# A change to a kernel

A Trainium2 kernel in Tile. Each change is traced through the code before it is run; then its result is given, and at the end why.

## The inputs

From the reference program:

~~~python
kernel_name = 'mk_xattn_ffn_d1_seqx_r4_6fd75a'
~~~

The reference program's inputs, by name, type and shape:

~~~text
x: float32 [1, 2048, 256]
ctx_1024: float32 [1, 1601, 256]
mask_BxS2_bk0: bool [1, 1601]
L0_xattn_ln_x_g: float32 [256]
L0_xattn_ln_x_b: float32 [256]
L0_xattn_ln_l_g: float32 [256]
L0_xattn_ln_l_b: float32 [256]
L0_xattn_q_gamma: float32 [64]
L0_xattn_k_gamma: float32 [64]
L0_xattn_W_q: float32 [256, 256]
L0_xattn_W_kv: float32 [256, 512]
L0_xattn_W_out: float32 [256, 256]
L0_xattn_b_out: float32 [256]
L0_ffn_w1: float32 [1024, 256]
L0_ffn_conv_w: float32 [1024, 1, 3]
L0_ffn_conv_b: float32 [1024]
L0_ffn_w2: float32 [256, 1024]
~~~

## The kernel

This version passes the check below. Parts that the changes do not touch are left out, as marked.

~~~python
import math
from contextlib import ExitStack
import concourse.bass as bass
import concourse.tile as tile
from concourse import mybir
from concourse.bass import ts
from concourse.masks import make_identity
from concourse._compat import with_exitstack
F32 = mybir.dt.float32
BF16 = mybir.dt.bfloat16
I32 = mybir.dt.int32
U8 = mybir.dt.uint8
AF = mybir.ActivationFunctionType
ALU = mybir.AluOpType
AX = mybir.AxisListType
PSUM = bass.MemoryType.PSUM
P = 128
FMAX = 3.4028234663852886e38
MAGIC = 12582912.0
LN_EPS = 1e-5
LAG = 30.0
RMS_EPS = 1e-8
QUANT_EPS = 1e-5
# ... lines 24 to 46 left out
):
    nc = tc.nc
    _, NL, D = x.shape
    NX = latent_ctx.shape[1]
    DH = q_gamma.shape[0]
    H = D // DH
    NPAIR = H * DH // P
    ND = D // P
    HID = w1.shape[0]
    NH = HID // P
    NQB = NL // P
    G = 256
    QPG = G // P
    NG = NL // G
    QW = 512
    NU = NL // QW
    NSUB = QW // P
    assert QW == 512 and NSUB * D == NPAIR * QW
    assert D == 256 and NPAIR == 2 and NL % 512 == 0
    x_t = x.rearrange("o (n p) d -> p (o n) d", p=P)
    out_t = out.rearrange("o (n p) d -> p (o n) d", p=P)
    NCB = (NX + P - 1) // P
    NLB = NL // P
    NKB = NCB + NLB
    NK = NKB * P
    const = ctx.enter_context(tc.tile_pool(name="const", bufs=1))
    sm = ctx.enter_context(tc.tile_pool(name="sm", bufs=4))
    ident = const.tile([P, P], F32, name="ident")
    make_identity(nc, ident)
    ident16 = const.tile([P, P], BF16, name="ident16")
    nc.vector.tensor_copy(ident16, ident)
    ones = const.tile([P, P], F32, name="ones")
    nc.gpsimd.memset(ones, 1.0)
    ones16 = const.tile([P, P], BF16, name="ones16")
    nc.vector.memset(ones16, 1.0)
    neg_half = const.tile([P, 2 * H], F32, name="neg_half")
    nc.gpsimd.memset(neg_half, -0.5)
    def inverse_root(x, floor, op, rows, shape, gpsimd=nc.gpsimd):
        gpsimd.tensor_scalar(x, x, floor, None, op)
        e = neg_half[:rows, : shape[-1]] if len(shape) == 1 else neg_half[
            :rows, : shape[0] * shape[1]
        ].rearrange("p (a b) -> p a b", a=shape[0])
        gpsimd.tensor_tensor(x, x, e, ALU.pow)
    wo_sb = const.tile([P, ND, D], F32, name="wo_sb")
    bo_sb = const.tile([P, D], F32, name="bo_sb")
    w1T = const.tile([P, ND, HID], BF16, name="w1T")
    w2T = const.tile([P, NH, D], BF16, name="w2T")
    cw_sb = const.tile([P, NH, 3], F32, name="cw_sb")
    cb_sb = const.tile([P, NH], F32, name="cb_sb")
    w_mean = const.tile([P, 2], F32, name="w_mean")
    maskc = const.tile([P, NCB], F32, name="maskc")
    OFF = 16
    xq_all = const.tile([P, ND, NL + 2 * OFF], BF16, name="xq_all")
    units1 = const.tile([P, NQB], F32, name="units1")
    for edge in (OFF - 1, OFF + NL):
        nc.gpsimd.memset(xq_all[:, :, edge : edge + 1], 0.0)
    q_un = [const.tile([P, NPAIR * QW], F32, name=f"q_un{g}") for g in range(NU)]
    qT = [t.rearrange("p (j q) -> p j q", j=NPAIR) for t in q_un]
    x1 = [q_un[qb // NSUB].rearrange("p (s d) -> p s d", d=D)[:, qb % NSUB, :] for qb in range(NQB)]
    NC = QW // 32
    sel = const.tile([P, NC], F32, name="sel")
# ... lines 108 to 110 left out
    second = const.tile([P, 1], F32, name="second")
    nc.vector.memset(second, 0.0)
    for base in (32, 96):
        nc.vector.memset(second[base : base + 32, :], -1.0)
    att = ExitStack()
    keys = att.enter_context(tc.tile_pool(name="keys", bufs=1))
    kT = keys.tile([P, NPAIR, NK], F32, name="kT")
    v_sb = keys.tile([P, NKB, D], F32, name="v_sb")
    if NX % P:
        nc.gpsimd.memset(kT[:, :, NX : NCB * P], 0.0)
        nc.gpsimd.memset(v_sb[:, NCB - 1, :], 0.0)
    mxp = att.enter_context(tc.tile_pool(name="mxp", bufs=2))
    ps_1 = ctx.enter_context(tc.tile_pool(name="ps_1", bufs=1, space=PSUM))
    ps_b = att.enter_context(tc.tile_pool(name="ps_b", bufs=3, space=PSUM))
    ps_o = att.enter_context(tc.tile_pool(name="ps_o", bufs=1, space=PSUM))
    def big(name):
        return ps_b.tile([P, 2, 512], F32, tag="big", name=name)
    def bank(name, shape, dtype=F32):
        return ps_1.tile(shape, dtype, tag="bank", name=name)
    def halves(hh):
        return slice(hh * DH, (hh + 1) * DH)
    class InOrder:
        def __init__(self, engine):
            self.engine = engine
        def __getattr__(self, name):
            def call(*args, **kwargs):
                return tc.keep_in_program_order(getattr(self.engine, name)(*args, **kwargs))
            return call
    tensor, vector = InOrder(nc.tensor), InOrder(nc.vector)
    scalar, gpsimd = InOrder(nc.scalar), InOrder(nc.gpsimd)
    units = [(g, pr) for g in range(NU) for pr in range(NPAIR)]
    looked = [NCB] if behind is not None else [*range(NCB, NKB), *range(NCB)]
    NLK = len(looked)
    mxs = {}
    if behind is not None:
        lag = const.tile([P, len(units) * NKB], F32, name="lag")
    def raw_scores(u, j, st, start=True, tensor=tensor):
        g, pr = units[u]
        for hh in range(2):
            tensor.matmul(
                st[:, hh, :], kT[halves(hh), pr, ts(j, P)], qT[g][halves(hh), pr, :],
                start=start, stop=True,
            )
    def look(u, n, free=False):
        j = looked[n]
        if n == 0:
            mxs[u] = mxp.tile([P, 2, NC, NLK], F32, tag="mxs", name="mxs")
        st = big("sa")
        raw_scores(u, j, st, tensor=nc.tensor if free else tensor)
        if j < NCB:
            sg = mxp.tile([P, 2, QW], F32, tag="sg", name="sg")
# ... lines 162 to 170 left out
    def column_maxima(u, vector=vector):
        m1 = sm.tile([P, 2 * NC], F32, tag="m1", name="m1", bufs=2)
        vector.tensor_reduce(
            m1, mxs.pop(u).rearrange("p h c j -> p (h c) j"), AX.X, ALU.max
        )
        m4 = sm.tile([P, 4, 2 * NC], F32, tag="m4", name="m4", bufs=2)
        vector.tensor_copy(m4, m1.unsqueeze(1).to_broadcast([P, 4, 2 * NC]))
        return m4
    def transpose_maxima(m4, tensor=tensor):
        tp = bank("tpm", [P, 2, P])
        tensor.transpose(tp[:, 0, :], m4.rearrange("p a b -> p (a b)"), ident)
        return tp
    def row_maxima(tp, vector=vector):
        nm = sm.tile([P, 32], F32, tag="nm", name="nm", bufs=2)
        hi = sm.tile([P, 32], BF16, tag="hi", name="hi", bufs=2)
        for dst in (hi, nm):
            vector.tensor_reduce(
                dst, tp[:, 0, :].rearrange("p (a i) -> p i a", a=4), AX.X, ALU.max,
                negate=True,
            )
        return tp, nm, hi
    def place_maxima(u, tp, nm, hi, vector=vector):
        val = tp[:, 1, :32]
        vector.scalar_tensor_tensor(val, hi, second, nm, ALU.mult, ALU.add)
        rows = sm.tile([P, NC, 32], BF16, tag="rows", name="rows", bufs=2)
        vector.tensor_tensor(
            rows, val.unsqueeze(1).to_broadcast([P, NC, 32]),
            sel.unsqueeze(2).to_broadcast([P, NC, 32]), ALU.mult,
        )
        shifts[u] = rows.rearrange("p c i -> p (c i)")
    with tc.tile_pool(name="pro", bufs=1, side="right") as pro, tc.tile_pool(
        name="pw", bufs=2, side="right"
    ) as pw:
# ... lines 204 to 210 left out
        def load(i):
            latent, t0, nb, rows = groups[i]
            t = pw.tile([P, 4, D], F32, tag="tok", name="tok", bufs=8)
            if latent:
                nc.sync.dma_start(t, x_t[:, t0 // P : t0 // P + 4, :])
            else:
                nc.sync.dma_start(
                    t[:rows, :nb, :],
                    latent_ctx[0, t0 : t0 + nb * rows, :].rearrange("(b p) d -> p b d", p=rows),
                )
            toks[i] = t
        load(0)
        load(1)
        def column(name, src):
            t = pro.tile([P, ND], F32, name=name)
            nc.scalar.dma_start(t, src.rearrange("(c p) -> p c", p=P))
            return t
        def head_column(name, src):
            t = pro.tile([P, 1], F32, name=name)
            for i in range(P // DH):
                nc.scalar.dma_start(t[i * DH : (i + 1) * DH, :], src.rearrange("(d o) -> d o", o=1))
            return t
        lg, lb = column("lg", ln_l_g), column("lb", ln_l_b)
        wkv_sb = pro.tile([P, ND, 2 * D], F32, name="wkv_sb")
        nc.scalar.dma_start(wkv_sb, w_kv.rearrange("(c p) o -> p c o", p=P))
        wq_sb = pro.tile([P, ND, D], F32, name="wq_sb")
# ... lines 237 to 239 left out
        mask8c = pro.tile([P, NCB], U8, name="mask8c")
# ... lines 241 to 251 left out
        def normalize(i):
            latent, _, nb, rows = groups[i]
            t = toks[i]
            st = pw.tile([P, 4, 6], F32, tag="st", name="st")
            mv = pw.tile([P, 4, 2], F32, tag="mv", name="mv")
            rs = pw.tile([P, 4], F32, tag="rs", name="rs")
# ... lines 258 to 273 left out
        def to_features(i):
# ... lines 275 to 278 left out
            feats[i] = pw.tile([P, ND, 512], F32, tag="feat", name="feat")
# ... lines 280 to 291 left out
        def head_norm(src, nb, rows, gamma, dst, then):
            raw = pw.tile([P, 2, D], F32, tag="raw", name="raw", bufs=4)
            sq = pw.tile([P, 2, D], F32, tag="sq", name="sq")
            ss = pw.tile([P, 2, H], F32, tag="ss", name="ss", bufs=4)
# ... lines 296 to 303 left out
            def finish():
                nn = pw.tile([P, 2, D], F32, tag="nn", name="nn")
# ... lines 306 to 310 left out
                tp = ps_o.tile([P, NPAIR, 2 * P], F32, tag="ot", name="tph")
# ... lines 312 to 320 left out
        def project_kv(j, nb, rows, feat, c0):
# ... lines 322 to 332 left out
            )
        def project_q(qb, feat, c0):
            qp = bank("qp", [P, 2, D])
            for b in range(2):
                for c in range(ND):
                    nc.tensor.matmul(
                        qp[:, b, :], feat[:, c, c0 + b * P : c0 + (b + 1) * P], wq_sb[:, c, :],
                        start=(c == 0), stop=(c == ND - 1),
                    )
            g, s = divmod(qb, NSUB)
            head_norm(qp, 2, P, qg, qT[g][:, :, s * P : (s + 2) * P], lambda: None)
        def parts(i):
            latent, t0, nb, rows = groups[i]
            feat = feats.pop(i)
            if latent:
                for b in range(0, nb, 2):
                    yield lambda b=b: project_q(t0 // P + b, feat, b * P)
            for b in range(0, nb, 2):
                n = min(2, nb - b)
                j = t0 // P + b + (NCB if latent else 0)
                yield lambda j=j, n=n, b=b: project_kv(j, n, rows, feat, b * P)
        w_parts = [[], []]
        def fetch_weights():
            for i, w in enumerate((w1, w2)):
                src = w.rearrange("(k a p) d -> p k a d", p=P, k=2)
                for k in range(2):
                    t = pro.tile([P, 4 * D], F32, name=f"w_sb{i}{k}")
                    nc.sync.dma_start(t.rearrange("p (a d) -> p a d", d=w.shape[1]), src[:, k])
                    w_parts[i].append(t)
        def weight_steps(i):
            part = pro.tile([P, 2], F32, name=f"part{i}")
            wr = pro.tile([P, 1], F32, name=f"wr{i}")
            wi = pro.tile([P, NH * D], BF16, name=f"wi{i}")
# ... lines 366 to 390 left out
        def first_maxima():
            for n in range(NLK):
                look(0, n, free=True)
            mx = transpose_maxima(column_maxima(0, nc.vector), nc.tensor)
            place_maxima(0, *row_maxima(mx, nc.vector), nc.vector)
# ... lines 396 to 401 left out
        for i in range(len(groups)):
# ... lines 403 to 406 left out
            for n, part in enumerate(parts(i)):
# ... lines 408 to 414 left out
                if len(later) > 2:
                    later.pop(0)()
            if i == 1 and NLK == 1:
                first_maxima()
        while later:
            later.pop(0)()
        for step in weight_work:
            next(step)
        if NLK > 1:
            first_maxima()
    plan = {}
    FRONT, MID, END = range(3)
    def at(k, call, when):
        plan.setdefault((k, when), []).append(call)
    def quant_scales(amax, n, vector=nc.vector):
        vector.tensor_scalar(amax, amax, QUANT_EPS, None, ALU.max)
        sc = sm.tile([P, QPG], F32, tag="qsc", name="qsc")
        vector.reciprocal(sc[:, :n], amax)
        vector.tensor_scalar(sc[:, :n], sc[:, :n], 127.0, None, ALU.mult)
        return sc
    def product_units(amax, i):
        vector.tensor_scalar(amax, amax, w_mean[:, i : i + 1], 1.0 / 127.0, ALU.mult, ALU.mult)
    def as_rows(cols, n):
        cm = sm.tile([P, QPG, P], F32, tag="cm", name="cm", bufs=2)
        for i in range(n):
            gpsimd.tensor_scalar(cm[:, i, :], ones, cols[:, i : i + 1], None, ALU.mult)
        return cm
    def repeat_rows(tp, cm):
        for i in range(QPG):
            tensor.transpose(tp[:, i, :], cm[:, i, :], ident)
    wk = ctx.enter_context(tc.tile_pool(name="wk", bufs=1, side="right"))
    ptp = ctx.enter_context(tc.tile_pool(name="ptp", bufs=8, side="right"))
    acp = ctx.enter_context(tc.tile_pool(name="acp", bufs=2, side="right"))
    with att:
        def scores(u, j):
            st = big("st")
            rows = shifts[u]
            for hh in range(2):
                tensor.matmul(
                    st[:, hh, :], ones16[halves(hh), :], rows[halves(hh), :],
                    start=True, stop=False,
                )
            raw_scores(u, j, st, start=False)
            return st
        def exponential(u, j, st):
            pt = ptp.tile([P, 2, QW], F32, tag="pt", name="pt")
            i = u * NKB + j
            scalar.activation(
                pt, st, AF.Exp, bias=maskc[:, j : j + 1] if j < NCB else 0.0,
                accum_out=None if behind is None else lag[:, i : i + 1],
            )
            return pt
        def attend(u, j, pt, ot, first, last):
            g, pr = units[u]
            for hh in range(2):
                h = 2 * pr + hh
                tensor.matmul(
                    ot[halves(hh), :], v_sb[:, j, h * DH : (h + 1) * DH], pt[:, hh, :],
                    start=first, stop=last,
                )
        def add_dma(dst, src, first=False):
            if first:
                gpsimd.dma_start(dst, src)
            else:
                gpsimd.dma_start(dst, src, accum_op=ALU.add)
        def add_up(k, b, n, pt, sums):
            acc, acd, acp_ = sums
            if n == 0 or n == 2:
                add_dma(sums[(b + n // 2) % 2], pt, b < 2)
            elif b == 0:
                gpsimd.tensor_copy(acp_, pt)
            else:
                gpsimd.tensor_tensor(acp_, acp_, pt, ALU.add)
        def finish_unit(k, sums, dst):
            box = {}
            acc, acd, acp_ = sums
            def denominators():
                box["dn"] = bank("dn", [P, QW])
                for hh in range(2):
                    tensor.matmul(
                        box["dn"][halves(hh), :], ones[:, :DH], acc[:, hh, :],
                        start=True, stop=True,
                    )
            def divide():
                vector.reciprocal(box["dn"], box["dn"])
                vector.tensor_tensor(dst, dst, box["dn"], ALU.mult)
            at(k + 1, lambda: add_dma(acd, acp_), FRONT)
            at(k + 3, lambda: add_dma(acc, acd), FRONT)
            at(k + 5, denominators, MID)
            at(k + 5, divide, END)
        def finish_block(k, qb, oT, sub):
            box = {}
            def project_out():
                box["po"] = bank("po", [P, D])
                for c in range(ND):
                    tensor.matmul(
                        box["po"], oT[:, c, ts(sub, P)], wo_sb[:, c, :],
                        start=(c == 0), stop=(c == ND - 1),
                    )
            def residual():
                vector.tensor_tensor(x1[qb], box["po"], x1[qb], ALU.add)
                st = sm.tile([P, 6], F32, tag="st3", name="st3")
                box["mv"] = sm.tile([P, 2], F32, tag="mv3", name="mv3")
                vector.bn_stats(st, x1[qb])
                vector.bn_aggr(box["mv"], st)
            def inverse_deviation():
                inverse_root(box["mv"][:, 1:2], LN_EPS, ALU.add, P, (1,), gpsimd)
            def normalize():
                box["y"] = wk.tile([P, D], F32, tag="y", name="y")
                vector.tensor_scalar(
                    box["y"], x1[qb], box["mv"][:, 0:1], box["mv"][:, 1:2], ALU.subtract, ALU.mult
                )
                vector.tensor_reduce(
                    units1[:, qb : qb + 1], box["y"], AX.X, ALU.max, apply_absolute_value=True
                )
                box["sc"] = quant_scales(units1[:, qb : qb + 1], 1, vector)
            def quantize():
                vector.tensor_scalar(box["y"], box["y"], box["sc"][:, 0:1], None, ALU.mult)
                box["yq"] = wk.tile([P, D], BF16, tag="yq", name="yq", bufs=2)
                vector.tensor_scalar(box["yq"], box["y"], MAGIC, -MAGIC, ALU.add, ALU.add)
            def transpose():
                t0 = OFF + qb * P
                for c in range(ND):
                    tc.keep_in_program_order(nc.sync.dma_start(
                        xq_all[:, c, t0 : t0 + P], box["yq"][:, ts(c, P)], transpose=True
                    ))
            def bias():
                gpsimd.tensor_tensor(x1[qb], x1[qb], bo_sb, ALU.add)
            for n, call in (
                (-1, bias), (0, project_out), (0, residual), (1, inverse_deviation), (2, normalize),
                (2, quantize), (2, transpose),
            ):
                at(k + n, call, MID if call is project_out else END)
        assert NKB == 29 and NCB == 13
        beats = [[NCB + i, i] for i in range(NCB)] + [list(range(2 * NCB, NKB))]
        NB = len(beats)
        AHEAD = NCB - 3 if NLK > 1 else 1
        pts = {}
        def unit_beat(k):
            u, b = divmod(k, NB)
            return (u, b, beats[b]) if u < len(units) else (u, b, [])
        for j in beats[0]:
            pts[0, j] = exponential(0, j, scores(0, j))
        oT = mx = ot = sums = None
        for k in range(len(units) * NB):
            u, b, blocks = unit_beat(k)
            v, _, following = unit_beat(k + 1)
            g, pr = units[u]
            ahead = u + 1 < len(units)
            if b == 0:
                if pr == 0:
                    oT = wk.tile([P, NPAIR, QW], F32, tag="oT", name="oT", bufs=2)
                ot = ps_o.tile([P, QW], F32, tag="ot", name="ot")
                sums = [
                    acp.tile([P, 2, QW], F32, tag=t, name=t) for t in ("acc", "acd", "acp")
                ]
            for call in plan.pop((k, FRONT), []):
                call()
            for n, j in enumerate(blocks):
                add_up(k, b, n, pts[u, j], sums)
            for j in following:
                pts[v, j] = exponential(v, j, scores(v, j))
            if ahead:
                for n in range(NLK):
                    if n * AHEAD // NLK == b:
                        look(u + 1, n)
                if b == AHEAD:
                    mx = column_maxima(u + 1)
            for call in plan.pop((k, MID), []):
                call()
            for n, j in enumerate(blocks):
                attend(u, j, pts.pop((u, j)), ot, (b, n) == (0, 0), (b, n) == (NB - 1, 2))
            if b == NB - 1:
                vector.tensor_copy(oT[:, pr, :], ot)
            for call in plan.pop((k, END), []):
                call()
            if ahead and b == AHEAD + 1:
                mx = transpose_maxima(mx)
            if ahead and b == AHEAD + 2:
                place_maxima(u + 1, *row_maxima(mx))
            if b == NB - 1:
                finish_unit(k + 1, sums, oT[:, pr, :])
                if pr == NPAIR - 1:
                    nc.sync.dma_start(
                        q_un[g].rearrange("p (s d) -> p s d", d=D), x_t[:, ts(g, NSUB), :]
                    )
                    for sub in range(NSUB):
                        finish_block(k + 8 + 2 * sub, g * NSUB + sub, oT, sub)
    fp = ctx.enter_context(tc.tile_pool(name="fp", bufs=2))
    ps_h = ctx.enter_context(tc.tile_pool(name="ps_h", bufs=2, space=PSUM))
    ps_f = ctx.enter_context(tc.tile_pool(name="ps_f", bufs=2, space=PSUM))
    ps_y = ctx.enter_context(tc.tile_pool(name="ps_y", bufs=1, space=PSUM))
    ib_all = fp.tile([P, NL + 2], F32, name="ib_all", bufs=1)
    for edge in (0, NL + 1):
        nc.gpsimd.memset(ib_all[:, edge : edge + 1], 0.0)
    NP = NH // 2
    groups_ = [{} for _ in range(NG)]
    chunk = {}
    def small(name):
        return ps_f.tile([P, QPG, P], F32, tag="small", name=name)
    def unit_rows(g):
        cols = units1[:, g * QPG : (g + 1) * QPG]
        product_units(cols, 0)
        groups_[g]["cm"] = as_rows(cols, QPG)
    def unit_spread(g):
        tb = small("tpu")
        repeat_rows(tb, groups_[g].pop("cm"))
        scalar.copy(ib_all[:, 1 + g * G : 1 + (g + 1) * G], tb.rearrange("p i t -> p (i t)"))
    def hidden(s):
        g, c = s // NP, s % NP * 2
        ph = ps_h.tile([P, 2, 512], F32, tag="ph", name="ph")
        for j in range(2):
            for k in range(ND):
                tensor.matmul(
                    ph[:, j, : G + 2], w1T[:, k, ts(c + j, P)],
                    xq_all[:, k, OFF - 1 + g * G : OFF + 1 + g * G + G], start=(k == 0), stop=(k == ND - 1),
                )
        chunk[s] = {"ph": ph}
    def dequantize(s):
        t0 = s // NP * G
        h = fp.tile([P, 2, G + 2], F32, tag="h", name="h", bufs=3)
        vector.tensor_tensor(
            h, chunk[s].pop("ph")[:, :, : G + 2],
            ib_all[:, t0 : t0 + G + 2].unsqueeze(1).to_broadcast([P, 2, G + 2]), ALU.mult,
        )
        chunk[s]["h"] = h
    def taps(s):
        c = s % NP * 2
        h = chunk[s]["h"]
        pre = fp.tile([P, 2, G], F32, tag="pre", name="pre", bufs=3)
        side = fp.tile([P, 3, G], F32, tag="side", name="side", bufs=2)
        for j in range(2):
            scalar.activation(
                pre[:, j, :], h[:, j, 1 : G + 1], AF.Identity,
                bias=cb_sb[:, c + j : c + j + 1], scale=cw_sb[:, c + j, 1:2],
            )
            scalar.activation(side[:, j, :], h[:, j, 0:G], AF.Copy, scale=cw_sb[:, c + j, 0:1])
        scalar.activation(side[:, 2, :], h[:, 1, 2 : G + 2], AF.Copy, scale=cw_sb[:, c + 1, 2:3])
        chunk[s].update(pre=pre, side=side)
    def last_tap(s):
        c = s % NP * 2
        h, pre, side = chunk[s]["h"], chunk[s]["pre"], chunk[s]["side"]
        gpsimd.tensor_tensor(side[:, 1, :], side[:, 1, :], side[:, 2, :], ALU.add)
        vector.scalar_tensor_tensor(
            pre[:, 0, :], h[:, 0, 2 : G + 2], cw_sb[:, c, 2:3], pre[:, 0, :], ALU.mult, ALU.add
        )
        gpsimd.tensor_tensor(pre, pre, side[:, 0:2, :], ALU.add)
    def silu(s):
        g, c = s // NP, s % NP * 2
        if c == 0:
            groups_[g]["t"] = fp.tile([P, G, NH], F32, tag="t", name="t", bufs=3)
        t = groups_[g]["t"][:, :, c : c + 2]
        scalar.activation(t.rearrange("p t c -> p c t"), chunk.pop(s)["pre"], AF.Silu)
    def magnitudes(g):
        b = groups_[g]
        b["m"] = fp.tile([P, G], F32, tag="m", name="m")
        vector.tensor_reduce(b["m"], b["t"], AX.X, ALU.max, apply_absolute_value=True)
    def columns(g):
        b = groups_[g]
        b["tp"] = small("tpa")
        for i in range(QPG):
            tensor.transpose(b["tp"][:, i, :], b["m"][:, ts(i, P)], ident)
    def scales(g):
        b = groups_[g]
        b["unit"] = sm.tile([P, QPG], F32, tag="am2", name="am2")
        vector.tensor_reduce(b["unit"], b.pop("tp"), AX.X, ALU.max)
        sc = quant_scales(b["unit"], QPG, vector)
        b["cm"] = as_rows(sc, QPG)
        product_units(b["unit"], 1)
    def scales_spread(g):
        b = groups_[g]
        b["tb"] = small("tpb")
        repeat_rows(b["tb"], b.pop("cm"))
    def rounding(g, i):
        b = groups_[g]
        part = b["t"][:, ts(i, P), :]
        vector.tensor_tensor(
            part, part, b["tb"][:, i, :].unsqueeze(2).to_broadcast([P, P, NH]), ALU.mult
        )
        if i == 0:
            b["hq"] = fp.tile([P, G, NH], BF16, tag="hq", name="hq")
        vector.tensor_scalar(b["hq"][:, ts(i, P), :], part, MAGIC, -MAGIC, ALU.add, ALU.add)
    def product(g):
        b = groups_[g]
        b["py"] = ps_y.tile([P, QPG, D], F32, tag="py", name="py")
        for i in range(QPG):
            for c in range(NH):
                tensor.matmul(
                    b["py"][:, i, :], b["hq"][:, ts(i, P), c], w2T[:, c, :],
                    start=(c == 0), stop=(c == NH - 1),
                )
    def residual_out(g):
        b = groups_[g]
        for i in range(QPG):
            qb = g * QPG + i
            res = fp.tile([P, D], F32, tag="res", name="res", bufs=3)
            vector.scalar_tensor_tensor(
                res, b["py"][:, i, :], b["unit"][:, i : i + 1], x1[qb], ALU.mult, ALU.add
            )
            nc.sync.dma_start(out_t[:, qb, :], res)
    later_pieces = {
        6: (magnitudes,), 7: (columns, scales),
        8: (scales_spread, lambda g: rounding(g, 0)), 9: (lambda g: rounding(g, 1),),
        10: (product,), 11: (residual_out,),
    }
    last = NG * NP
    def slot(s):
        if s == 0:
            unit_spread(0)
            unit_spread(1)
            hidden(0)
        if 0 <= s - 2 < last:
            silu(s - 2)
        if s < last:
            dequantize(s)
            taps(s)
        if s % NP == 3 and s // NP + 2 < NG:
            unit_rows(s // NP + 2)
        if 0 <= s - 1 < last:
            last_tap(s - 1)
        for g in range(NG):
            for call in later_pieces.get(s - g * NP, ()):
                call(g)
            if g > 1 and s == (g - 2) * NP + 3:
                unit_spread(g)
        if s + 1 < last:
            hidden(s + 1)
    unit_rows(0)
    unit_rows(1)
    for s in range(last + NP + 4):
        for when in (FRONT, MID):
            for call in plan.pop((len(units) * NB + s, when), []):
                call()
        slot(s)
        for call in plan.pop((len(units) * NB + s, END), []):
            call()
    assert not plan
    if behind is not None:
        worst = sm.tile([P, 1], F32, tag="worst", name="worst")
        nc.vector.tensor_reduce(worst, lag, AX.X, ALU.max)
        nc.vector.tensor_scalar(worst, worst, math.exp(LAG), None, ALU.is_gt)
        many = ps_f.tile([P, QPG, P], F32, tag="small", name="many")
        nc.tensor.matmul(many[:, 0, 0:1], ones, worst, start=True, stop=True)
        nc.vector.tensor_copy(behind, many[:, 0, 0:1])
@with_exitstack
def kernel_body(ctx: ExitStack, tc: tile.TileContext, *args: bass.AP):
    flags = ctx.enter_context(tc.tile_pool(name="flags", bufs=1))
    behind = flags.tile([P, 1], I32, name="behind")
    layer(tc, *args, behind)
    count = tc.nc.values_load(behind[0:1, 0:1], min_val=0, max_val=P)
    with tc.If(count > 0):
        layer(tc, *args, None)
_INS = [
    'x', 'ctx_1024', 'mask_BxS2_bk0',
# ... lines 769 to 772 left out
_OUTS = [((1, 2048, 256), 'float32')]
def kernel(**inputs):
# ... lines 775 to 781 left out
    for name in _INS:
        a = _np.ascontiguousarray(inputs[name])
        arrays[f"in_{name}_dram"] = a
        args.append(nc.dram_tensor(f"in_{name}_dram", a.shape, _mybir.dt.from_np(a.dtype), kind="ExternalInput").ap())
    for i, (shape, dtype) in enumerate(_OUTS):
        dt = _mybir.dt.from_np(_np.dtype(dtype))
        args.append(nc.dram_tensor(f"out_{i}_dram", shape, dt, kind="ExternalOutput").ap())
# ... lines 789 to 794 left out
~~~

## The check

Each version is built for the chip and then run in the instruction-level simulator with its race detector on. The run must end, and the outputs must be finite and agree with the reference within bounds. A version can fail by a data race, a semaphore race, a deadlock, NaN or inf, wrong values, a read of memory that it has not written, or a refusal by the build. The simulator fills memory that was never written with NaN and refuses most reads of bytes that still belong to an earlier tile. Tile gives a tile its slot at its first write; tiles of one tag take their slots in the order in which the code first writes them, while other ready work may be reordered; a deadlock over slots is found when the kernel is built. The race detector takes semaphore waits and drains, with what follows from them, as order. Queue order serves between TensorE's matmuls and transposes, except in the row-tile case below; on another engine it does not order a compute instruction's write after an earlier compute instruction's read, whatever the distance. It also counts as data races, when nothing orders them, two engines on one PSUM bank and 32-partition quadrant, reads included; two matmuls from different row tiles of one tiling mode into one bank and quadrant; and two Pool instructions in which different Q7 cores both read or both write the same 16 partitions, the cores being counted from each operand's start partition. A wait on an engine's compute instruction covers its earlier compute instructions. Most reads of SBUF or PSUM bytes last written under another tensor's name are refused, padding included.

## Change 1, to the kernel above

~~~diff
--- before.py
+++ after.py
@@ -73,8 +73,6 @@
     sm = ctx.enter_context(tc.tile_pool(name="sm", bufs=4))
     ident = const.tile([P, P], F32, name="ident")
     make_identity(nc, ident)
-    ident16 = const.tile([P, P], BF16, name="ident16")
-    nc.vector.tensor_copy(ident16, ident)
     ones = const.tile([P, P], F32, name="ones")
     nc.gpsimd.memset(ones, 1.0)
     ones16 = const.tile([P, P], BF16, name="ones16")
@@ -119,7 +117,7 @@
     if NX % P:
         nc.gpsimd.memset(kT[:, :, NX : NCB * P], 0.0)
         nc.gpsimd.memset(v_sb[:, NCB - 1, :], 0.0)
-    mxp = att.enter_context(tc.tile_pool(name="mxp", bufs=2))
+    mxp = att.enter_context(tc.tile_pool(name="mxp", bufs=1 if behind is None else 2))
     ps_1 = ctx.enter_context(tc.tile_pool(name="ps_1", bufs=1, space=PSUM))
     ps_b = att.enter_context(tc.tile_pool(name="ps_b", bufs=3, space=PSUM))
     ps_o = att.enter_context(tc.tile_pool(name="ps_o", bufs=1, space=PSUM))
@@ -423,7 +421,7 @@
         if NLK > 1:
             first_maxima()
     plan = {}
-    FRONT, MID, END = range(3)
+    FRONT, MID, END, LATE = range(4)
     def at(k, call, when):
         plan.setdefault((k, when), []).append(call)
     def quant_scales(amax, n, vector=nc.vector):
@@ -443,7 +441,9 @@
         for i in range(QPG):
             tensor.transpose(tp[:, i, :], cm[:, i, :], ident)
     wk = ctx.enter_context(tc.tile_pool(name="wk", bufs=1, side="right"))
-    ptp = ctx.enter_context(tc.tile_pool(name="ptp", bufs=8, side="right"))
+    ptp = ctx.enter_context(
+        tc.tile_pool(name="ptp", bufs=4 if behind is None else 6, side="right")
+    )
     acp = ctx.enter_context(tc.tile_pool(name="acp", bufs=2, side="right"))
     with att:
         def scores(u, j):
@@ -477,31 +477,34 @@
                 gpsimd.dma_start(dst, src)
             else:
                 gpsimd.dma_start(dst, src, accum_op=ALU.add)
-        def add_up(k, b, n, pt, sums):
-            acc, acd, acp_ = sums
-            if n == 0 or n == 2:
+        def add_up(b, n, pt, sums):
+            if n != 1:
                 add_dma(sums[(b + n // 2) % 2], pt, b < 2)
-            elif b == 0:
-                gpsimd.tensor_copy(acp_, pt)
+        def add_up_vector(b, pt, sums):
+            if b == 0:
+                vector.tensor_copy(sums[2], pt)
             else:
-                gpsimd.tensor_tensor(acp_, acp_, pt, ALU.add)
-        def finish_unit(k, sums, dst):
+                vector.tensor_tensor(sums[2], sums[2], pt, ALU.add)
+        def finish_unit(k, sums, dst, end):
             box = {}
-            acc, acd, acp_ = sums
+            acc, acd, acv = sums
             def denominators():
                 box["dn"] = bank("dn", [P, QW])
-                for hh in range(2):
-                    tensor.matmul(
-                        box["dn"][halves(hh), :], ones[:, :DH], acc[:, hh, :],
-                        start=True, stop=True,
-                    )
+                terms = [acv, acc, acd] if end else [acc]
+                for n, term in enumerate(terms):
+                    for hh in range(2):
+                        tensor.matmul(
+                            box["dn"][halves(hh), :], ones[:, :DH], term[:, hh, :],
+                            start=(n == 0), stop=(n == len(terms) - 1),
+                        )
             def divide():
                 vector.reciprocal(box["dn"], box["dn"])
                 vector.tensor_tensor(dst, dst, box["dn"], ALU.mult)
-            at(k + 1, lambda: add_dma(acd, acp_), FRONT)
-            at(k + 3, lambda: add_dma(acc, acd), FRONT)
-            at(k + 5, denominators, MID)
-            at(k + 5, divide, END)
+            if not end:
+                at(k + 1, lambda: add_dma(acd, acv), FRONT)
+                at(k + 3, lambda: add_dma(acc, acd), FRONT)
+            at(k if end else k + 5, denominators, MID)
+            at(k if end else k + 5, divide, END)
         def finish_block(k, qb, oT, sub):
             box = {}
             def project_out():
@@ -530,7 +533,7 @@
                 box["sc"] = quant_scales(units1[:, qb : qb + 1], 1, vector)
             def quantize():
                 vector.tensor_scalar(box["y"], box["y"], box["sc"][:, 0:1], None, ALU.mult)
-                box["yq"] = wk.tile([P, D], BF16, tag="yq", name="yq", bufs=2)
+                box["yq"] = wk.tile([P, D], BF16, tag="yq", name="yq")
                 vector.tensor_scalar(box["yq"], box["y"], MAGIC, -MAGIC, ALU.add, ALU.add)
             def transpose():
                 t0 = OFF + qb * P
@@ -538,13 +541,143 @@
                     tc.keep_in_program_order(nc.sync.dma_start(
                         xq_all[:, c, t0 : t0 + P], box["yq"][:, ts(c, P)], transpose=True
                     ))
+            def unit_row():
+                product_units(units1[:, qb : qb + 1], 0)
+                box["cm"] = as_rows(units1[:, qb : qb + 1], 1)
+            def unit_spread():
+                tb = bank("tpu", [P, P])
+                tensor.transpose(tb, box["cm"][:, 0, :], ident)
+                scalar.copy(ib_all[:, 1 + qb * P : 1 + (qb + 1) * P], tb)
             def bias():
                 gpsimd.tensor_tensor(x1[qb], x1[qb], bo_sb, ALU.add)
             for n, call in (
                 (-1, bias), (0, project_out), (0, residual), (1, inverse_deviation), (2, normalize),
-                (2, quantize), (2, transpose),
+                (2, quantize), (2, transpose), (2, unit_row), (3, unit_spread),
             ):
                 at(k + n, call, MID if call is project_out else END)
+        fp = att.enter_context(tc.tile_pool(name="fp", bufs=2))
+        ib_all = fp.tile([P, NL + 2], F32, name="ib_all", bufs=1)
+        for edge in (0, NL + 1):
+            nc.gpsimd.memset(ib_all[:, edge : edge + 1], 0.0)
+        NP = NH // 2
+        NC2 = NH // 2
+        groups_ = [{} for _ in range(NG)]
+        chunk = {}
+        def hidden(s):
+            g, c = s // NP, s % NP * 2
+            ph = big("ph")
+            for j in range(2):
+                for k in range(ND):
+                    tensor.matmul(
+                        ph[:, j, : G + 2], w1T[:, k, ts(c + j, P)],
+                        xq_all[:, k, OFF - 1 + g * G : OFF + 1 + g * G + G], start=(k == 0), stop=(k == ND - 1),
+                    )
+            chunk[s] = {"ph": ph}
+        def dequantize(s):
+            t0 = s // NP * G
+            h = fp.tile([P, 2, G + 2], F32, tag="h", name="h")
+            vector.tensor_tensor(
+                h, chunk[s].pop("ph")[:, :, : G + 2],
+                ib_all[:, t0 : t0 + G + 2].unsqueeze(1).to_broadcast([P, 2, G + 2]), ALU.mult,
+            )
+            chunk[s]["h"] = h
+        def first_taps(s):
+            c = s % NP * 2
+            h = chunk[s]["h"]
+            pre = fp.tile([P, 2, G], F32, tag="pre", name="pre", bufs=3)
+            side = fp.tile([P, 3, G], F32, tag="side", name="side")
+            chunk[s].update(pre=pre, side=side)
+            for j in range(2):
+                scalar.activation(
+                    pre[:, j, :], h[:, j, 1 : G + 1], AF.Identity,
+                    bias=cb_sb[:, c + j : c + j + 1], scale=cw_sb[:, c + j, 1:2],
+                )
+            scalar.activation(side[:, 0, :], h[:, 0, 0:G], AF.Copy, scale=cw_sb[:, c, 0:1])
+        def second_taps(s):
+            c = s % NP * 2
+            h, side = chunk[s]["h"], chunk[s]["side"]
+            scalar.activation(side[:, 1, :], h[:, 1, 0:G], AF.Copy, scale=cw_sb[:, c + 1, 0:1])
+            scalar.activation(side[:, 2, :], h[:, 1, 2 : G + 2], AF.Copy, scale=cw_sb[:, c + 1, 2:3])
+        def last_tap(s):
+            c = s % NP * 2
+            h, pre, side = chunk[s]["h"], chunk[s]["pre"], chunk[s]["side"]
+            gpsimd.tensor_tensor(side[:, 1, :], side[:, 1, :], side[:, 2, :], ALU.add)
+            vector.scalar_tensor_tensor(
+                pre[:, 0, :], h[:, 0, 2 : G + 2], cw_sb[:, c, 2:3], pre[:, 0, :], ALU.mult, ALU.add
+            )
+            gpsimd.tensor_tensor(pre, pre, side[:, 0:2, :], ALU.add)
+        def silu(s):
+            g, c = s // NP, s % NP * 2
+            if c % NC2 == 0:
+                t = fp.tile([P, G, NC2], F32, tag="t", name="t", bufs=4)
+                groups_[g].setdefault("t", []).append(t)
+            t = groups_[g]["t"][-1][:, :, c % NC2 : c % NC2 + 2]
+            scalar.activation(t.rearrange("p t c -> p c t"), chunk.pop(s)["pre"], AF.Silu)
+        def magnitudes(g, i):
+            b = groups_[g]
+            m = fp.tile([P, G], F32, tag="m", name="m")
+            vector.tensor_reduce(m, b["t"][i], AX.X, ALU.max, apply_absolute_value=True)
+            if i:
+                vector.tensor_tensor(m, m, b["m"], ALU.max)
+            b["m"] = m
+        def columns(g):
+            b = groups_[g]
+            b["tp"] = bank("tpa", [P, QPG, P])
+            for i in range(QPG):
+                tensor.transpose(b["tp"][:, i, :], b["m"][:, ts(i, P)], ident)
+        def scales(g):
+            b = groups_[g]
+            b["unit"] = sm.tile([P, QPG], F32, tag="am2", name="am2")
+            vector.tensor_reduce(b["unit"], b.pop("tp"), AX.X, ALU.max)
+            sc = quant_scales(b["unit"], QPG, vector)
+            b["cm"] = as_rows(sc, QPG)
+            product_units(b["unit"], 1)
+        def rounding(g):
+            b = groups_[g]
+            tb = bank("tpb", [P, QPG, P])
+            repeat_rows(tb, b.pop("cm"))
+            for t in b["t"]:
+                vector.tensor_tensor(
+                    t, t, tb.rearrange("p i t -> p (i t)").unsqueeze(2).to_broadcast([P, G, NC2]),
+                    ALU.mult,
+                )
+            b["hq"] = fp.tile([P, G, NH], BF16, tag="hq", name="hq", bufs=1)
+            for i, t in enumerate(b["t"]):
+                vector.tensor_scalar(b["hq"][:, :, ts(i, NC2)], t, MAGIC, -MAGIC, ALU.add, ALU.add)
+        def product(g, i):
+            b = groups_[g]
+            if i == 0:
+                b["py"] = big("py")[:, :QPG, :D]
+            for c in range(NH):
+                tensor.matmul(
+                    b["py"][:, i, :], b["hq"][:, ts(i, P), c], w2T[:, c, :],
+                    start=(c == 0), stop=(c == NH - 1),
+                )
+        def residual_out(g):
+            b = groups_[g]
+            for i in range(QPG):
+                qb = g * QPG + i
+                res = fp.tile([P, D], F32, tag="res", name="res")
+                vector.scalar_tensor_tensor(
+                    res, b["py"][:, i, :], b["unit"][:, i : i + 1], x1[qb], ALU.mult, ALU.add
+                )
+                nc.sync.dma_start(out_t[:, qb, :], res)
+        def feed_forward(g, k, pace):
+            for n in range(NP):
+                s, t = g * NP + n, k + n * pace
+                for m, call in (
+                    (-1, hidden), (0, dequantize), (0, first_taps), (1, second_taps), (1, last_tap),
+                    (3, silu),
+                ):
+                    at(t + m, lambda call=call, s=s: call(s), LATE)
+                if n % 2:
+                    at(t + 4, lambda n=n: magnitudes(g, n // 2), LATE)
+            t = k + (NP - 1) * pace
+            for m, call in (
+                (5, columns), (5, scales), (6, rounding), (7, lambda g: product(g, 0)),
+                (8, lambda g: product(g, 1)), (9, residual_out),
+            ):
+                at(t + m, lambda call=call: call(g), LATE)
         assert NKB == 29 and NCB == 13
         beats = [[NCB + i, i] for i in range(NCB)] + [list(range(2 * NCB, NKB))]
         NB = len(beats)
@@ -555,6 +688,8 @@
             return (u, b, beats[b]) if u < len(units) else (u, b, [])
         for j in beats[0]:
             pts[0, j] = exponential(0, j, scores(0, j))
+        for g, k in enumerate((43, 67, 75, 95, 103, 118, 126, 134)):
+            feed_forward(g, k, 2)
         oT = mx = ot = sums = None
         for k in range(len(units) * NB):
             u, b, blocks = unit_beat(k)
@@ -566,12 +701,12 @@
                     oT = wk.tile([P, NPAIR, QW], F32, tag="oT", name="oT", bufs=2)
                 ot = ps_o.tile([P, QW], F32, tag="ot", name="ot")
                 sums = [
-                    acp.tile([P, 2, QW], F32, tag=t, name=t) for t in ("acc", "acd", "acp")
+                    acp.tile([P, 2, QW], F32, tag=t, name=t) for t in ("acc", "acd", "acv")
                 ]
             for call in plan.pop((k, FRONT), []):
                 call()
             for n, j in enumerate(blocks):
-                add_up(k, b, n, pts[u, j], sums)
+                add_up(b, n, pts[u, j], sums)
             for j in following:
                 pts[v, j] = exponential(v, j, scores(v, j))
             if ahead:
@@ -583,179 +718,42 @@
             for call in plan.pop((k, MID), []):
                 call()
             for n, j in enumerate(blocks):
-                attend(u, j, pts.pop((u, j)), ot, (b, n) == (0, 0), (b, n) == (NB - 1, 2))
+                attend(u, j, pts[u, j], ot, (b, n) == (0, 0), (b, n) == (NB - 1, 2))
             if b == NB - 1:
                 vector.tensor_copy(oT[:, pr, :], ot)
             for call in plan.pop((k, END), []):
                 call()
+            add_up_vector(b, pts[u, blocks[1]], sums)
+            for j in blocks:
+                del pts[u, j]
             if ahead and b == AHEAD + 1:
                 mx = transpose_maxima(mx)
             if ahead and b == AHEAD + 2:
                 place_maxima(u + 1, *row_maxima(mx))
             if b == NB - 1:
-                finish_unit(k + 1, sums, oT[:, pr, :])
+                finish_unit(k + 1, sums, oT[:, pr, :], not ahead)
                 if pr == NPAIR - 1:
                     nc.sync.dma_start(
                         q_un[g].rearrange("p (s d) -> p s d", d=D), x_t[:, ts(g, NSUB), :]
                     )
                     for sub in range(NSUB):
-                        finish_block(k + 8 + 2 * sub, g * NSUB + sub, oT, sub)
-    fp = ctx.enter_context(tc.tile_pool(name="fp", bufs=2))
-    ps_h = ctx.enter_context(tc.tile_pool(name="ps_h", bufs=2, space=PSUM))
-    ps_f = ctx.enter_context(tc.tile_pool(name="ps_f", bufs=2, space=PSUM))
-    ps_y = ctx.enter_context(tc.tile_pool(name="ps_y", bufs=1, space=PSUM))
-    ib_all = fp.tile([P, NL + 2], F32, name="ib_all", bufs=1)
-    for edge in (0, NL + 1):
-        nc.gpsimd.memset(ib_all[:, edge : edge + 1], 0.0)
-    NP = NH // 2
-    groups_ = [{} for _ in range(NG)]
-    chunk = {}
-    def small(name):
-        return ps_f.tile([P, QPG, P], F32, tag="small", name=name)
-    def unit_rows(g):
-        cols = units1[:, g * QPG : (g + 1) * QPG]
-        product_units(cols, 0)
-        groups_[g]["cm"] = as_rows(cols, QPG)
-    def unit_spread(g):
-        tb = small("tpu")
-        repeat_rows(tb, groups_[g].pop("cm"))
-        scalar.copy(ib_all[:, 1 + g * G : 1 + (g + 1) * G], tb.rearrange("p i t -> p (i t)"))
-    def hidden(s):
-        g, c = s // NP, s % NP * 2
-        ph = ps_h.tile([P, 2, 512], F32, tag="ph", name="ph")
-        for j in range(2):
-            for k in range(ND):
-                tensor.matmul(
-                    ph[:, j, : G + 2], w1T[:, k, ts(c + j, P)],
-                    xq_all[:, k, OFF - 1 + g * G : OFF + 1 + g * G + G], start=(k == 0), stop=(k == ND - 1),
-                )
-        chunk[s] = {"ph": ph}
-    def dequantize(s):
-        t0 = s // NP * G
-        h = fp.tile([P, 2, G + 2], F32, tag="h", name="h", bufs=3)
-        vector.tensor_tensor(
-            h, chunk[s].pop("ph")[:, :, : G + 2],
-            ib_all[:, t0 : t0 + G + 2].unsqueeze(1).to_broadcast([P, 2, G + 2]), ALU.mult,
-        )
-        chunk[s]["h"] = h
-    def taps(s):
-        c = s % NP * 2
-        h = chunk[s]["h"]
-        pre = fp.tile([P, 2, G], F32, tag="pre", name="pre", bufs=3)
-        side = fp.tile([P, 3, G], F32, tag="side", name="side", bufs=2)
-        for j in range(2):
-            scalar.activation(
-                pre[:, j, :], h[:, j, 1 : G + 1], AF.Identity,
-                bias=cb_sb[:, c + j : c + j + 1], scale=cw_sb[:, c + j, 1:2],
-            )
-            scalar.activation(side[:, j, :], h[:, j, 0:G], AF.Copy, scale=cw_sb[:, c + j, 0:1])
-        scalar.activation(side[:, 2, :], h[:, 1, 2 : G + 2], AF.Copy, scale=cw_sb[:, c + 1, 2:3])
-        chunk[s].update(pre=pre, side=side)
-    def last_tap(s):
-        c = s % NP * 2
-        h, pre, side = chunk[s]["h"], chunk[s]["pre"], chunk[s]["side"]
-        gpsimd.tensor_tensor(side[:, 1, :], side[:, 1, :], side[:, 2, :], ALU.add)
-        vector.scalar_tensor_tensor(
-            pre[:, 0, :], h[:, 0, 2 : G + 2], cw_sb[:, c, 2:3], pre[:, 0, :], ALU.mult, ALU.add
-        )
-        gpsimd.tensor_tensor(pre, pre, side[:, 0:2, :], ALU.add)
-    def silu(s):
-        g, c = s // NP, s % NP * 2
-        if c == 0:
-            groups_[g]["t"] = fp.tile([P, G, NH], F32, tag="t", name="t", bufs=3)
-        t = groups_[g]["t"][:, :, c : c + 2]
-        scalar.activation(t.rearrange("p t c -> p c t"), chunk.pop(s)["pre"], AF.Silu)
-    def magnitudes(g):
-        b = groups_[g]
-        b["m"] = fp.tile([P, G], F32, tag="m", name="m")
-        vector.tensor_reduce(b["m"], b["t"], AX.X, ALU.max, apply_absolute_value=True)
-    def columns(g):
-        b = groups_[g]
-        b["tp"] = small("tpa")
-        for i in range(QPG):
-            tensor.transpose(b["tp"][:, i, :], b["m"][:, ts(i, P)], ident)
-    def scales(g):
-        b = groups_[g]
-        b["unit"] = sm.tile([P, QPG], F32, tag="am2", name="am2")
-        vector.tensor_reduce(b["unit"], b.pop("tp"), AX.X, ALU.max)
-        sc = quant_scales(b["unit"], QPG, vector)
-        b["cm"] = as_rows(sc, QPG)
-        product_units(b["unit"], 1)
-    def scales_spread(g):
-        b = groups_[g]
-        b["tb"] = small("tpb")
-        repeat_rows(b["tb"], b.pop("cm"))
-    def rounding(g, i):
-        b = groups_[g]
-        part = b["t"][:, ts(i, P), :]
-        vector.tensor_tensor(
-            part, part, b["tb"][:, i, :].unsqueeze(2).to_broadcast([P, P, NH]), ALU.mult
-        )
-        if i == 0:
-            b["hq"] = fp.tile([P, G, NH], BF16, tag="hq", name="hq")
-        vector.tensor_scalar(b["hq"][:, ts(i, P), :], part, MAGIC, -MAGIC, ALU.add, ALU.add)
-    def product(g):
-        b = groups_[g]
-        b["py"] = ps_y.tile([P, QPG, D], F32, tag="py", name="py")
-        for i in range(QPG):
-            for c in range(NH):
-                tensor.matmul(
-                    b["py"][:, i, :], b["hq"][:, ts(i, P), c], w2T[:, c, :],
-                    start=(c == 0), stop=(c == NH - 1),
-                )
-    def residual_out(g):
-        b = groups_[g]
-        for i in range(QPG):
-            qb = g * QPG + i
-            res = fp.tile([P, D], F32, tag="res", name="res", bufs=3)
-            vector.scalar_tensor_tensor(
-                res, b["py"][:, i, :], b["unit"][:, i : i + 1], x1[qb], ALU.mult, ALU.add
-            )
-            nc.sync.dma_start(out_t[:, qb, :], res)
-    later_pieces = {
-        6: (magnitudes,), 7: (columns, scales),
-        8: (scales_spread, lambda g: rounding(g, 0)), 9: (lambda g: rounding(g, 1),),
-        10: (product,), 11: (residual_out,),
-    }
-    last = NG * NP
-    def slot(s):
-        if s == 0:
-            unit_spread(0)
-            unit_spread(1)
-            hidden(0)
-        if 0 <= s - 2 < last:
-            silu(s - 2)
-        if s < last:
-            dequantize(s)
-            taps(s)
-        if s % NP == 3 and s // NP + 2 < NG:
-            unit_rows(s // NP + 2)
-        if 0 <= s - 1 < last:
-            last_tap(s - 1)
-        for g in range(NG):
-            for call in later_pieces.get(s - g * NP, ()):
-                call(g)
-            if g > 1 and s == (g - 2) * NP + 3:
-                unit_spread(g)
-        if s + 1 < last:
-            hidden(s + 1)
-    unit_rows(0)
-    unit_rows(1)
-    for s in range(last + NP + 4):
-        for when in (FRONT, MID):
-            for call in plan.pop((len(units) * NB + s, when), []):
+                        finish_block(
+                            k + 8 + 2 * sub if ahead else k + 2 + sub, g * NSUB + sub, oT, sub
+                        )
+            for call in plan.pop((k, LATE), []):
                 call()
-        slot(s)
-        for call in plan.pop((len(units) * NB + s, END), []):
-            call()
-    assert not plan
+        while plan:
+            k += 1
+            for when in (FRONT, MID, END, LATE):
+                for call in plan.pop((k, when), []):
+                    call()
     if behind is not None:
         worst = sm.tile([P, 1], F32, tag="worst", name="worst")
         nc.vector.tensor_reduce(worst, lag, AX.X, ALU.max)
         nc.vector.tensor_scalar(worst, worst, math.exp(LAG), None, ALU.is_gt)
-        many = ps_f.tile([P, QPG, P], F32, tag="small", name="many")
-        nc.tensor.matmul(many[:, 0, 0:1], ones, worst, start=True, stop=True)
-        nc.vector.tensor_copy(behind, many[:, 0, 0:1])
+        many = bank("many", [P, 1])
+        nc.tensor.matmul(many, ones, worst, start=True, stop=True)
+        nc.vector.tensor_copy(behind, many)
 @with_exitstack
 def kernel_body(ctx: ExitStack, tc: tile.TileContext, *args: bass.AP):
     flags = ctx.enter_context(tc.tile_pool(name="flags", bufs=1))
~~~

### Trace

1. The diff in order:
   - `ident16` is dropped.
   - `mxp` gets 1 or 2 buffers, and `ptp` drops from 8 to 4 or 6.
   - A `LATE` phase is added.
   - `add_up` splits. The middle block's sum moves from Pool to `add_up_vector`, on tile `acv`.
   - `finish_unit` gains `end`, which sums three terms in PSUM tile `dn`.
   - `yq` drops to 1 buffer.
   - `unit_row` and `unit_spread` join `finish_block`, using PSUM tag `bank`.
   - The feed-forward moves into the attention scope. `ph` and `py` use tag `big`; `tpa`, `tpb` and `tpu` use tag `bank`. `t` is split into halves.
   - `feed_forward` is planned at 43, 67, 75, 95, 103, 118, 126 and 134.
   - The main loop runs `LATE` calls last, and a drain loop replaces `slot`.
   - `many` moves to `bank`.

2. Sizes.
   - `assert NKB == 29 and NCB == 13` gives NLB = 16, so NL = 2048, NU = 4, eight units and NG = 8.
   - `pro.tile([P, 4 * D])` filled from `(k a p) d` with k=2 gives HID = 1024, so NH = 8, NP = 4 and NC2 = 4.
   - `beats` has 14 entries, so k runs 0 to 111.
   - The first call has `behind`, so `looked = [NCB]`, NLK = 1 and `AHEAD` = 1.

3. PSUM space: `ps_1` takes 1 bank, `ps_b` 3×2 = 6 and `ps_o` 1. That is 8 of 8.

4. SBUF space for the first call, per partition in bytes, from the printed tiles.
   - const with flags: 38624 (`q_un` 16384, `xq_all` 8320, `w1T` and `w2T` 8192, `lag` 928, and the rest).
   - sm 6400, keys 59392, and mxp 256, because j = 13 takes no `sg`.
   - wk 9728, ptp 6×4096 = 24576, acp 24576.
   - fp: 8224+4160+6144+6144+16384+2048+4096+2048 = 49248.
   - The total is 212800. The Trainium skill's SBUF page leaves about 208 KiB, which is 212992. It fits narrowly, if the unseen const lines add no tile.
   - The second call has ptp 16384, mxp 7808 and no `lag` or `worst`, giving 211104.

5. Is `xq_all` or `ib_all` read before it is written?
   - Blocks 0 to 3 finish from k = 27 at K = 35, 37, 39, 41. Transposes come at K+2 and spreads at K+3.
   - Group 0 runs `hidden(0)` at 42 and touches the first column of block 2, which is transposed at 41. `dequantize` at 43 needs block 2's spread from 42 END.
   - Group 3 (k=95) needs block 8 with K = 91: transpose 93, spread 94, `hidden` at 94 LATE.
   - Group 5 (k=118) needs block 12 with K = 113: transpose 115, spread 116, `hidden` at 117.
   - Group 7 ends at the zeroed edge column. Every writer is issued first, and Tile adds the waits.

6. Is the end variant of `denominators` sound? `terms = [acv, acc, acd]` holds three complete partial sums, because the merging DMAs are skipped under `end`. The start flag is on n = 0 only. The two halves write partitions 0–63 and 64–127 from the same 128 rows, so they are different column quadrants. `at(k, denominators, MID)` with k = 112 is met by the drain loop, where `k += 1` gives 112, and `divide` follows at END. `project_out` comes at 113 MID. This is in order.

7. Does `del pts` or the late `add_up_vector` lose a tile? `attend` now reads without popping, `add_up_vector` reads `blocks[1]`, and then the keys are deleted. At b = 13 there are three blocks: n = 0 and 2 go to the DMAs and n = 1 to VectorE. All are covered.

8. `cm` has two buffers. `scales` for group 4 lands at 114 and `rounding` at 115, with one `unit_row` at 115 END between. Row 116 follows spread 116, since sub 0's calls are inserted earlier. At most two live at once.

9. Tag `bank` has one slot, so it needs a walk. `transpose_maxima` writes `tpm` at b = AHEAD+1 = 2, after END. Its last readers, `row_maxima` and `place_maxima`, come at b = 3, after END. For each u up to 6, `tpm` therefore stays live across the LATE phase of b = 2 and FRONT, MID and END of b = 3. The question is whether another `bank` tile is first written inside a window.
   - The windows start at k = 2, 16, 30, 44, 58, 72 and 86.
   - `dn` is written at 19, 33, 47, 61, 75, 89 and 103, outside them.
   - `po` at 35–41, 63–69 and 91–97 is outside.
   - `tpu` at 44 END and 72 END precedes `tpm` in its beat.
   - `columns` and `rounding` fall at k0+6+5 and k0+6+6. Group 0 gives 54 and 55; group 1 gives 78 and 79; group 2, with k0 = 75, gives 86 and 87.
   - 86 = 6×14+2, so u = 6 and b = 2, and `ahead` is true. Group 2 lies inside the window.

10. The order at k = 86 and 87, from the loop body:
   - TensorE at 86, after END: `tensor.transpose(tp[:, 0, :], ...)` fills `tpm`, taking the only slot.
   - TensorE at 86 LATE: `columns(2)` first writes `tpa`, same tag. It must wait for `tpm` to be released.
   - VectorE at 86 LATE: `vector.tensor_reduce(b["unit"], b.pop("tp"), ...)` in `scales(2)` must wait for `tpa`.
   - VectorE at 87, after END: `row_maxima` and `place_maxima` read `tpm` for the last time and so release it.

11. Can VectorE run the 87 readers ahead of the 86 reduction? `vector` is `InOrder(nc.vector)`, whose calls go through `tc.keep_in_program_order`. `row_maxima(tp, vector=vector)` and `place_maxima(..., vector=vector)` take that same object, and the loop passes no override. So the reduction precedes them. Program order cannot be satisfied: `tpa` waits for `tpm`'s release, the release waits for VectorE to pass `scales(2)`, and `scales(2)` waits for `tpa`. The slot cannot go to `tpa` first either, since tiles of a tag are first written in code order.

12. Could the same pattern have been harmless elsewhere? In the second call AHEAD = 10, so `tpm` lives from b = 11 to b = 12, and `tpu` at 68 END falls inside. There TensorE waits for VectorE, but the copy of `tpu` is on ScalarE, so VectorE does not depend on it and the wait clears. At 86 the reader of the new tile is VectorE itself, which closes the loop.

13. Weighing: space, schedule data order and PSUM groups hold where printed. The `bank` cycle at k = 86 in the first call depends on no timing, and slot cycles are found when the kernel is built. The forecast is a deadlock at build, ahead of any simulated value or race.

Verdict before the run: it deadlocks (chance of passing: 5 in 100).

### Result

The version deadlocked.

~~~text
DeadlockException: Deadlock detected!
Tile tpa_3564 (needed by I-3565, InstMatmult from kernel.py::135) is waiting for a slot of tag 'bank' of pool 'ps_1' (bufs=1); all of that tag's slots are held by tpm_3562.
If the tiles on a line above must be live at the same time, raise bufs= for their tag or give some of them another tag.
  line 787, in kernel: with _tile.TileContext(nc) as tc:
~~~

## Trying a fix

Steps 9 to 11 found it: `tpa_3564` is group 2's, started at 75 and due at 86 LATE, and `tpm_3562` holds the one `bank` slot until 87. Starting that group at 76 puts `columns` after `place_maxima` in beat 87. No other printed start meets the window.

~~~diff
--- before.py
+++ after.py
@@ -689,5 +689,5 @@
         for j in beats[0]:
             pts[0, j] = exponential(0, j, scores(0, j))
-        for g, k in enumerate((43, 67, 75, 95, 103, 118, 126, 134)):
+        for g, k in enumerate((43, 67, 76, 95, 103, 118, 126, 134)):
             feed_forward(g, k, 2)
         oT = mx = ot = sums = None
~~~

`tpa` moves to 87 LATE and `tpb` to 88, both after the last reads of `tpm`; the second call's windows at 81 and 95 stay clear. Group 1's `py` and group 2's last `ph` share beat 82, leaving one `big` slot, which the three scores can take in turn. Group 2 ends at 91, before `hidden` at 94, and no size changes. The narrow margin and the unprinted second call's looks remain risks. Chance of passing: 80 in 100.

The patched version passed the check.

The run confirms that group 2 started at 76 builds and passes; the patched version was not run on a chip. The patch cures the fault for the check, since `columns` now follows `tpm`'s last reads. It gives up one beat of group 2's planned start and nothing else of the change. The schedule stays hand-tuned: another start that puts `columns` in a `tpm` window would bring the cycle back.

## Why change 1 failed

The deciding rule is the check's: tiles of one tag get their slots in the order in which the code first writes them. The program order that closes the cycle is the code's own, through `InOrder`. In the kernel before the change, `tpa` used tag `small` of `ps_f`, in the feed-forward after attention, so it never competed with `tpm`.

On a chip. The build stops while the instructions are being ordered, so no program exists and nothing reaches a chip.

The trace in hindsight. The forecast was right. Steps 9 to 11 decided it, and the message names the same two tiles.

Step 4's 212800 and 211104 bytes recount correctly, but the narrow margin rested on left-out const lines. The patched version changes no tile size, so its pass settles that the space suffices. It also clears under this check the `dn` sum of step 6 and the `cm` buffers of step 8. The trace named no second fault, and the run showed none.

To carry over. When phases move into one beat loop and share a one-slot tag, list each tile's beats from first write to last read, and check whether another tile of the tag is first written inside that span and one of the first tile's last readers must come, by an engine's kept order or through data, after an instruction that needs that other tile.
